# A change to a kernel

A Trainium2 kernel in Tile. Each change is traced through the code before it is run; then its result is given, and at the end why.

## The inputs

From the reference program:

~~~python
kernel_name = 'mk_perceiver_d1_seqx_r2_5fee95'
~~~

The reference program's inputs, by name, type and shape:

~~~text
x: float32 [32, 64, 512]
ctx_1024: float32 [32, 1601, 512]
mask_BxS2_bk0: bool [32, 1601]
L0_xattn_rms_scale: float32 [512]
L0_xattn_q_w: float32 [4, 512, 128]
L0_xattn_kv_w: float32 [2, 1, 512, 128]
L0_xattn_out_w: float32 [4, 128, 512]
L0_attn_WQ: float32 [512, 512]
L0_attn_WK: float32 [512, 512]
L0_attn_WV: float32 [512, 512]
L0_attn_WO: float32 [512, 512]
L0_ffn_W_fc: float32 [2048, 512]
L0_ffn_ln_w: float32 [2048]
L0_ffn_ln_b: float32 [2048]
L0_ffn_W_proj: float32 [512, 2048]
~~~

## The kernel

This version passes the check below. Parts that the changes do not touch are left out, as marked.

~~~python
from contextlib import ExitStack
import numpy as np
import concourse.bass as bass
import concourse.tile as tile
from concourse import mybir
# ... lines 6 to 11 stand in the diff
ALU = mybir.AluOpType
AX = mybir.AxisListType
PSUM = bass.MemoryType.PSUM
P = 128
B, T, D = 32, 64, 512
S = 1601
NT = B * T // P
DC = D // P
NH, HD = 4, 128
MASK_FILL = -2.3819763e38
# ... lines 22 to 31 stand in the diff
def perceiver_kernel(ctx: ExitStack, tc: tile.TileContext, a: dict, out: bass.AP):
    nc = tc.nc
    x_in = a["x"].rearrange("b t d -> (b t) d")
    out2 = out.rearrange("b t d -> (b t) d")
    mem = a["ctx_1024"]
    const = ctx.enter_context(tc.tile_pool(name="const", bufs=1))
    xpool = ctx.enter_context(tc.tile_pool(name="xres", bufs=1))
    small = ctx.enter_context(tc.tile_pool(name="small", bufs=4))
    norm = ctx.enter_context(tc.tile_pool(name="norm", bufs=2))
    ident = const.tile([P, P], F32, name="ident")
    make_identity(nc, ident)
    ones = const.tile([P, P], F32, name="ones")
    nc.vector.memset(ones, 1.0)
# ... lines 45 to 50 stand in the diff
        mv = small.tile([P, 2], F32, tag="mv", name=f"mv_{name}")
        nc.vector.bn_aggr(mv, stats)
        rs = small.tile([P, 1], F32, tag="rs", name=f"rs_{name}")
        nc.vector.tensor_scalar(rs, mv[:, 1:2], gain, eps, ALU.mult, ALU.add)
        nc.gpsimd.tensor_tensor(rs, rs, neghalf[:, 0:1], ALU.pow)
# ... lines 56 to 64 stand in the diff
        p2 = st.enter_context(tc.tile_pool(name="p2", bufs=2))
        p1 = st.enter_context(tc.tile_pool(name="p1", bufs=1))
        ps_kv = st.enter_context(tc.tile_pool(name="ps_kv", bufs=3, space=PSUM))
        ps_lg = st.enter_context(tc.tile_pool(name="ps_lg", bufs=2, space=PSUM))
        ps_m = st.enter_context(tc.tile_pool(name="ps_m", bufs=2, space=PSUM))
# ... lines 70 to 76 stand in the diff
            src = a["ctxT"][b].rearrange("(c p) s -> p c s", p=P)
            nc.sync.dma_start(ct[:, :, :w], src[:, :, s0 : s0 + w])
            cts[b, k] = ct
        def load_long(b, c0):
            ids = range(c0, min(NC, c0 + 2))
            nat = natp.tile([P, 2, D], F32, tag="nat", name=f"nat_{b}_{c0}")
            if rows(ids[-1]) == P:
                src = mem[b, c0 * P : (ids[-1] + 1) * P, :]
                nc.sync.dma_start(nat, src.rearrange("(c p) d -> p c d", p=P))
# ... lines 86 to 88 left out
        def squares(b, c0):
            if c0 == 0:
                msqs[b] = small.tile([P, NC], F32, tag="msq", name=f"msq_{b}")
                rstds[b] = small.tile([P, NC], F32, tag="rstd", name=f"rstd_{b}")
            nat = nats.pop((b, c0))
            for j, c in enumerate(range(c0, min(NC, c0 + 2))):
                n = rows(c)
                sq = p1.tile([P, D], F32, tag="sq", name=f"sq_{b}_{c}")
                nc.scalar.activation(
                    sq[:n], nat[:n, j, :], AF.Square, accum_out=msqs[b][:n, c : c + 1]
                )
        def inverse_rms(b, c0, c1):
            n = rows(c1 - 1) if c1 - c0 == 1 else P
            m, r = msqs[b][:n, c0:c1], rstds[b][:n, c0:c1]
# ... lines 103 to 120 stand in the diff
        nc.scalar.dma_start(ksin, a["ksin"])
# ... lines 122 to 146 stand in the diff
                kTs[b] = p2.tile([P, S], F32, tag="kT", name=f"kT_{b}")
# ... lines 148 to 154 stand in the diff
            at = slice(s0, s0 + w)
            nc.vector.tensor_tensor(t[:H, :w], ps[H:, :w], ksin[H:, at], ALU.mult)
            nc.vector.tensor_tensor(t[H:, :w], ps[:H, :w], ksin[:H, at], ALU.mult)
            nc.vector.tensor_tensor(u[:, :w], ps[:, :w], kcos[:, at], ALU.mult)
            nc.gpsimd.tensor_tensor(kTs[b][:, at], u[:, :w], t[:, :w], ALU.add)
        def values(b, k):
            w = SPANS[k][1]
            if k == 0:
                vs[b] = p2.tile([P, NC, HD], F32, tag="v", name=f"v_{b}")
            ct = cts.pop((b, k))
# ... lines 165 to 171 stand in the diff
            vTs[b, k] = vT
        def values_turned(b, k):
            vT, v, r = vTs.pop((b, k)), vs[b], rstds[b]
            tp = ps_m.tile([P, 4, HD], F32, tag="mm", name=f"vt_{b}_{k}")
            c0 = SPANS[k][0] // P
            ids = range(c0, c0 + 3 if k < 3 else NC)
            for j, c in enumerate(ids):
                n = rows(c)
                nc.tensor.transpose(tp[:n, j, :], vT[:, j * P : j * P + n], ident)
            nc.vector.tensor_tensor(
                v[:, c0 : c0 + 3, :],
                tp[:, :3, :],
                r[:, c0 : c0 + 3].unsqueeze(2).to_broadcast([P, 3, HD]),
                ALU.mult,
            )
            if k == 3:
                n = rows(NC - 1)
# ... lines 189 to 226 stand in the diff
            for c0 in range(0, NC, 2):
                ps = ps_lg.tile([P, 2, NQ], F32, tag="lg", name=f"ps_{b}_{c0}")
                lg = lgp.tile([P, 2, NQ], F32, tag="lg", name=f"lg_{b}_{c0}")
                ids = range(c0, min(NC, c0 + 2))
                for j, c in enumerate(ids):
                    n = rows(c)
                    nc.tensor.matmul(
                        ps[:n, j, :], kT[:, c * P : c * P + n], qT, start=True, stop=True
                    )
                for j, c in enumerate(ids):
                    n = rows(c)
                    nc.vector.tensor_scalar(
                        lg[:n, j, :],
                        ps[:n, j, :],
                        r[:n, c : c + 1],
                        bias[:n, b, c : c + 1],
                        ALU.mult,
                        ALU.add,
                    )
                n, m = rows(ids[-1]), len(ids)
                if c0 == 2:
                    nc.vector.tensor_tensor(mx, lgs[b][0], lg, ALU.max)
                elif c0 > 2:
                    nc.vector.tensor_tensor(mx[:n, :m], mx[:n, :m], lg[:n, :m], ALU.max)
                lgs[b].append(lg)
            nc.vector.tensor_tensor(mx[:, 0], mx[:, 0], mx[:, 1], ALU.max)
            mxs[b] = mx
        def exponentials(b):
            mx = mxs.pop(b)
            tp = ps_m.tile([P, 2, P], F32, tag="mm", name=f"mt_{b}")
            for j in range(2):
                nc.tensor.transpose(tp[:, j, :], mx[:, 0, j * P : (j + 1) * P], ident)
            top = small.tile([P, 2], F32, tag="top", name=f"top_{b}")
# ... lines 260 to 263 left out
            mb = ps_m.tile([P, NQ], F32, tag="mm", name=f"mb_{b}")
# ... lines 265 to 273 left out
        def attend(b):
            lg, v = lgs.pop(b), vs.pop(b)
            enc = ps_e.tile([P, NQ], F32, tag="enc", name=f"enc_{b}")
            for c in range(NC):
                n = rows(c)
                nc.tensor.matmul(
                    enc, v[:n, c, :], lg[c // 2][:n, c % 2, :], start=(c == 0), stop=(c == NC - 1)
                )
            tot = p2.tile([P, 2, NQ], F32, tag="tot", name=f"tot_{b}")
            nc.gpsimd.tensor_tensor(tot, lg[0], lg[1], ALU.add)
            for i in range(2, len(lg)):
                m = min(2, NC - 2 * i)
                n = rows(2 * i + m - 1)
                nc.gpsimd.tensor_tensor(tot[:n, :m], tot[:n, :m], lg[i][:n, :m], ALU.add)
            nc.gpsimd.tensor_tensor(tot[:, 0], tot[:, 0], tot[:, 1], ALU.add)
            sums = ps_m.tile([P, NQ], F32, tag="mm", name=f"sums_{b}")
            nc.tensor.matmul(sums, ones, tot[:, 0], start=True, stop=True)
            inv = p2.tile([P, NQ], F32, tag="inv", name=f"inv_{b}")
            nc.vector.reciprocal(inv, sums)
            t, s = b // 2, b % 2
            if s == 0:
                encTs[t] = p2.tile([P, NH, P], F32, tag="encT", name=f"encT_{t}")
            nc.vector.tensor_tensor(
                encTs[t][:, :, s * T : (s + 1) * T],
                enc.rearrange("p (h t) -> p h t", h=NH),
                inv.rearrange("p (h t) -> p h t", h=NH),
                ALU.mult,
            )
        def cross_out(t):
            encT = encTs.pop(t)
            o = ps_m.tile([P, D], F32, tag="mm", name=f"xo_{t}")
            for h in range(NH):
                nc.tensor.matmul(
                    o, encT[:, h, :], wo[:, h, :], start=(h == 0), stop=(h == NH - 1)
                )
            nc.vector.tensor_tensor(xs[t], o, xs[t], ALU.add)
# ... lines 310 to 320 left out
        for b in range(B):
            ahead = list(range(0, NC, 2)) if b + 1 < B else []
            for k in range(4):
                if b + 1 < B:
# ... lines 325 to 328 left out
                if b + 1 < B:
                    load_wide(b + 1, k)
                    for c0 in ahead[2 * k : 2 * k + 2]:
                        squares(b + 1, c0)
                if k == 0 and b > 0:
# ... lines 334 to 343 stand in the diff
            if b > 0:
                attend(b - 1)
            values_turned(b, 3)
            logits(b)
            if b > 0 and b % 2 == 0:
                cross_out(b // 2 - 1)
# ... lines 350 to 355 stand in the diff
        def piece(j, why):
            r = raw.tile([P, D], F32, tag="raw", name=f"raw_{why}_{name}_{j}")
            nc.sync.dma_start(r, dram(j))
            return r
        def gamma():
            part = small.tile([P, m], F32, tag="absum", name=f"absum_{name}")
            for j in range(m):
                nc.vector.tensor_reduce(
                    part[:, j : j + 1], piece(j, "g"), AX.X, ALU.add, apply_absolute_value=True
# ... lines 365 to 367 left out
            tot = psum.tile([P, D], F32, tag="mm", name=f"abstot_{name}")
# ... lines 369 to 372 left out
            nc.vector.tensor_scalar(thr[:, 1:2], thr[:, 0:1], -1.0, None, ALU.mult)
        def quarter(k):
            for j in range(k * m // 4, (k + 1) * m // 4):
                r = piece(j, "q")
                w = out[0][:, j, :]
                nc.vector.tensor_scalar(w, r, thr[:, 1:2], None, ALU.is_lt)
                nc.vector.scalar_tensor_tensor(
                    w, r, thr[:, 0:1], w.bitcast(F32), ALU.is_gt, ALU.subtract
                )
        return gamma, out.append, quarter
# ... lines 383 to 403 stand in the diff
            lambda j: a["W_fcT"][j // 4 * P : (j // 4 + 1) * P, j % 4 * D : (j % 4 + 1) * D],
            FC,
            FF * D,
            ps_m,
            raw,
            "fc",
        )
        f_ready(wf.rearrange("p c (k f) -> p (c k) f", f=D))
        p_gamma, p_ready, p_quarter = ternary(
            lambda j: a["W_projT"][j * P : (j + 1) * P, :], FC, FF * D, ps_m, raw, "proj"
        )
        def normed(g):
            xT = p2.tile([P, DC, GT * P], F32, tag="xT", name=f"axT_{g}")
            for t in range(GT):
                xn = centred(xs[g * GT + t], 1.0, 1e-5, f"a{g}_{t}")
                tp = ps_m.tile([P, DC, P], F32, tag="mm", name=f"atp_{g}_{t}")
# ... lines 420 to 423 left out
        made = {}
        def heads(g, xT):
# ... lines 426 to 429 left out
            def turned(w, dst, m, copy):
                ps = ps_m.tile([P, GT * P], F32, tag="mm", name=f"a{w}_{g}_{m}")
# ... lines 432 to 442 left out
                turned("WK", KT, i, nc.vector.tensor_copy)
                ps = ps_m.tile([P, D], F32, tag="mm", name=f"aV_{g}_{i}")
# ... lines 445 to 454 left out
        def scores(g, t, QT, KT):
# ... lines 456 to 475 left out
            nc.vector.tensor_reduce(mx, sh, AX.X, ALU.max)
            nc.gpsimd.tensor_tensor(
                sh, sh, mx.unsqueeze(2).to_broadcast([P, HEADS, P]), ALU.subtract
            )
            nc.scalar.activation(s, s, AF.Exp)
            tot = small.tile([P, HEADS], F32, tag="atot", name=f"atot_{g}_{t}")
            nc.vector.tensor_reduce(tot, sh, AX.X, ALU.add)
            nc.vector.reciprocal(tot, tot)
            nc.vector.tensor_tensor(
                sh, sh, tot.unsqueeze(2).to_broadcast([P, HEADS, P]), ALU.mult
# ... lines 486 to 492 stand in the diff
                    nc.tensor.transpose(tp[:, r, :], s[:, r, m, :], ident)
                eng = nc.vector.tensor_copy if m % 2 else nc.scalar.copy
                eng(pT[:, 4 * m : 4 * m + 4, :], tp)
            po = ps_o.tile([P, DC, P], F32, tag="po", name=f"po_{g}_{t}")
            for m in range(DC):
# ... lines 498 to 509 left out
        def self_out(g, t, oT):
            ps = ps_m.tile([P, D], F32, tag="mm", name=f"aout_{g}_{t}")
# ... lines 512 to 517 left out
        xT = normed(0)
        for _ in heads(0, xT):
# ... lines 520 to 522 left out
        xT = normed(1)
        pending = None
        for i in range(NT):
            g, t = i // GT, i % GT
            if t == 0 and g + 1 < NT // GT:
                steps = heads(g + 1, xT)
            if g + 1 < NT // GT:
                next(steps)
            after = None
            if i + 1 < NT:
                after = scores((i + 1) // GT, (i + 1) % GT, *made[(i + 1) // GT][:2])
            if pending:
                self_out(*pending)
            pending = (g, t, mix(g, t, s, made[g][2]))
            s = after
            if i == 2 * GT:
                p_gamma()
            if t == GT - 1:
                f_quarter(g)
# ... lines 542 to 548 stand in the diff
        ft = st.enter_context(tc.tile_pool(name="ft", bufs=3))
        ps_m = st.enter_context(tc.tile_pool(name="fs_m", bufs=2, space=PSUM))
        ps_t = st.enter_context(tc.tile_pool(name="fs_t", bufs=2, space=PSUM))
        ps_y = st.enter_context(tc.tile_pool(name="fs_y", bufs=GT, space=PSUM))
        wp = fw.tile([P, FC, D], F32R, name="wp")
        lnw = fw.tile([P, FC], F32, name="lnw")
        lnb = fw.tile([P, FC], F32, name="lnb")
        nc.scalar.dma_start(lnw, a["ln_w"])
        nc.scalar.dma_start(lnb, a["ln_b"])
        p_ready(wp)
        def hidden(t):
            xn = centred(xs[t], 1.0, 1e-5, f"f{t}")
            tp = ps_t.tile([P, DC, P], F32, tag="tp", name=f"ftp_{t}")
            for c in range(DC):
                nc.tensor.transpose(tp[:, c, :], xn[:, c * P : (c + 1) * P], ident)
            hi = fx.tile([P, DC, P], F32R, tag="fxh", name=f"fxh_{t}")
            lo = fx.tile([P, DC, P], F32R, tag="fxl", name=f"fxl_{t}")
            halves(hi, lo, tp)
            h = fg.tile([P, FF], F32, tag="h", name=f"h_{t}")
            stats = small.tile([P, 4, 6], F32, tag="fstats", name=f"fstats_{t}")
            for k in range(4):
                cols = slice(k * D, (k + 1) * D)
                ps = ps_m.tile([P, D], F32, tag="mm", name=f"fh_{t}_{k}")
                for i, part in enumerate((hi, lo)):
                    for c in range(DC):
                        nc.tensor.matmul(
                            ps,
                            part[:, c, :],
                            wf[:, c, cols],
# ... lines 578 to 580 left out
                nc.scalar.activation(h[:, cols], ps, AF.Gelu)
                nc.vector.bn_stats(stats[:, k, :], h[:, cols])
            mv = small.tile([P, 2], F32, tag="fmv", name=f"fmv_{t}")
            nc.vector.bn_aggr(mv, stats.rearrange("p k s -> p (k s)"))
            rs = small.tile([P, 1], F32, tag="frs", name=f"frs_{t}")
            nc.vector.tensor_scalar(rs, mv[:, 1:2], 1e-5, None, ALU.add)
            nc.gpsimd.tensor_tensor(rs, rs, neghalf[:, 0:1], ALU.pow)
            nc.vector.tensor_scalar(h, h, mv[:, 0:1], rs, ALU.subtract, ALU.mult)
            return h
        def turned(g, c, hs):
            tp = ps_t.tile([P, GT, P], F32, tag="tp", name=f"htp_{g}_{c}")
            for t in range(GT):
                nc.tensor.transpose(tp[:, t, :], hs[t][:, c * P : (c + 1) * P], ident)
            hT = ft.tile([P, GT, P], F32, tag="hT", name=f"hT_{g}_{c}")
            nc.scalar.activation(
                hT, tp, AF.Identity, scale=lnw[:, c : c + 1], bias=lnb[:, c : c + 1]
            )
            hi = ft.tile([P, GT, P], F32R, tag="hTh", name=f"hTh_{g}_{c}")
            lo = ft.tile([P, GT, P], F32R, tag="hTl", name=f"hTl_{g}_{c}")
            halves(hi, lo, hT)
            return hi, lo
        hs = []
        for t in range(GT):
            hs.append(hidden(t))
            p_quarter(t)
        for g in range(NT // GT):
            after = []
            ys = [ps_y.tile([P, D], F32, tag="y", name=f"y_{g}_{t}") for t in range(GT)]
            ahead = [turned(g, 0, hs), turned(g, 1, hs)]
            for c in range(FC):
# ... lines 611 to 613 left out
                for t in range(GT):
                    for i, part in enumerate(parts):
# ... lines 616 to 618 left out
                            wp[:, c, :],
                            start=(c == 0 and i == 0),
                            stop=(c == FC - 1 and i == 1),
                        )
                if c in (0, 4, 8, 11) and g + 1 < NT // GT:
                    after.append(hidden((g + 1) * GT + len(after)))
# ... lines 625 to 632 stand in the diff
    timescale = np.float32(10000.0) ** freq
# ... lines 634 to 639 stand in the diff
    q, k = np.arange(P)[:, None], np.arange(P)[None, :]
    seen = (q // T == k // T) & (k <= q)
    made = {
        "kcos": kc.T,
        "ksin": ks.T,
# ... lines 645 to 650 stand in the diff
    import concourse.bacc as bacc
    from concourse.bass_utils import run_bass_kernel_spmd
    given = {n: np.asarray(v) for n, v in inputs.items()}
    arrays = {n: given[n] for n in (
        "x", "ctx_1024", "L0_xattn_q_w", "L0_xattn_kv_w", "L0_xattn_out_w",
        "L0_attn_WQ", "L0_attn_WK", "L0_attn_WV", "L0_attn_WO",
    )}
# ... lines 658 to 663 stand in the diff
    arrays["ln_w"] = given["L0_ffn_ln_w"].reshape(FC, P).T
    arrays["ln_b"] = given["L0_ffn_ln_b"].reshape(FC, P).T
    arrays.update(constants())
    arrays = {n: np.ascontiguousarray(v) for n, v in arrays.items()}
    nc = bacc.Bacc("TRN2", target_bir_lowering=False, num_devices=1)
    aps = {
        n: nc.dram_tensor(f"in_{n}_dram", v.shape, mybir.dt.from_np(v.dtype), kind="ExternalInput").ap()
        for n, v in arrays.items()
# ... lines 672 to 677 left out
~~~

## The check

Each version is built for the chip and then run in the instruction-level simulator with its race detector on. The run must end, and the outputs must be finite and agree with the reference within bounds. A version can fail by a data race, a semaphore race, a deadlock, NaN or inf, wrong values, a read of memory that it has not written, or a refusal by the build. The simulator fills memory that was never written with NaN and refuses most reads of bytes that still belong to an earlier tile. Tile gives a tile its slot at its first write; tiles of one tag take their slots in the order in which the code first writes them, while other ready work may be reordered; a deadlock over slots is found when the kernel is built.

## Change 1, to the kernel above

~~~diff
--- before.py
+++ after.py
@@ -6,6 +6,7 @@
 from concourse._compat import with_exitstack
 from concourse.masks import make_identity
 F32 = mybir.dt.float32
+I32 = mybir.dt.int32
 F32R = mybir.dt.float32r
 U8 = mybir.dt.uint8
 AF = mybir.ActivationFunctionType
@@ -22,10 +23,16 @@
 HEADS, DK = 16, 32
 CAUSAL_FILL = -3.0e38
 FF = 2048
+GT = 4
+GT = 4
 FC = FF // P
 NC = -(-S // P)
 NQ = NH * T
 SPANS = [(0, 3 * P), (3 * P, 3 * P), (6 * P, 3 * P), (9 * P, S - 9 * P)]
+CAPS = [4] * 5 + [3] * 14 + [2] * 9 + [1] * 4
+ORDER = [r for pair in zip(range(B // 2), range(B - 1, 0, -1)) for r in pair]
+CAP = [CAPS[r] for r in ORDER]
+WIN = max(CAPS)
 def rows(c):
     return min(P, S - c * P)
 @with_exitstack
@@ -45,6 +52,8 @@
     neghalf = const.tile([P, HEADS], F32, name="neghalf")
     nc.vector.memset(neghalf, -0.5)
     xs = [xpool.tile([P, D], F32, tag=f"x{t}", name=f"x{t}") for t in range(NT)]
+    wf = const.tile([P, DC, FF], F32R, name="wf")
+    qT_all = wf.bitcast(F32).rearrange("p c (s h t) -> p (c s) h t", h=NH, t=T)
     def centred(src, gain, eps, name):
         stats = small.tile([P, 6], F32, tag="stats", name=f"stats_{name}")
         nc.vector.bn_stats(stats, src)
@@ -56,9 +65,333 @@
         xn = norm.tile([P, D], F32, tag="xn", name=f"xn_{name}")
         nc.vector.tensor_scalar(xn, src, mv[:, 0:1], rs, ALU.subtract, ALU.mult)
         return xn
+    H = HD // 2
+    wkv = const.tile([P, DC, 2, HD], F32, name="wkv")
+    wo = const.tile([P, NH, D], F32, name="wo")
+    turned_probs = wo.rearrange("p h (k q) -> p (h k) q", q=P)
+    ints = const.tile([1, B + 1], I32, name="ints")
     with ExitStack() as st:
+        q1 = st.enter_context(tc.tile_pool(name="q1", bufs=1))
+        q2 = st.enter_context(tc.tile_pool(name="q2", bufs=2))
+        q4 = st.enter_context(tc.tile_pool(name="q4", bufs=4))
+        qs_t = st.enter_context(tc.tile_pool(name="qs_t", bufs=2, space=PSUM))
+        qs_q = st.enter_context(tc.tile_pool(name="qs_q", bufs=4, space=PSUM))
+        qs_r = st.enter_context(tc.tile_pool(name="qs_r", bufs=1, space=PSUM))
+        wq = q1.tile([P, DC, NH, HD], F32, name="wq")
+        scale1 = q1.tile([P, DC], F32, name="scale1")
+        qcos = q1.tile([P, T], F32, name="qcos")
+        qsin = q1.tile([P, T], F32, name="qsin")
+        m8 = q1.tile([P, B, NC], U8, name="m8")
+        table = q1.tile([B, 5, B], F32, name="table")
+        steps = q1.tile([B, NC], F32, name="steps")
+        raws = {}
+        def fetch(t):
+            raws[t] = q4.tile([P, D], F32, tag="xraw", name=f"xraw_{t}")
+            nc.sync.dma_start(raws[t], x_in[t * P : (t + 1) * P, :])
+        nc.scalar.dma_start(scale1, a["rms"])
+        fetch(0)
+        for h in range(NH):
+            (nc.sync if h % 2 else nc.scalar).dma_start(
+                wq[:, :, h, :], a["L0_xattn_q_w"][h].rearrange("(c p) h -> p c h", p=P)
+            )
+        fetch(1)
+        nc.scalar.dma_start(m8, a["maskE"])
+        nc.sync.dma_start(qcos, a["qcos"])
+        nc.sync.dma_start(qsin, a["qsin"])
+        nc.scalar.dma_start(table, a["rank"])
+        nc.scalar.dma_start(steps, a["steps"])
+        fetch(2)
+        fetch(3)
+        for k in range(2):
+            nc.scalar.dma_start(
+                wkv[:, :, k], a["L0_xattn_kv_w"][k, 0].rearrange("(c p) h -> p c h", p=P)
+            )
+        nc.scalar.dma_start(wo, a["L0_xattn_out_w"].rearrange("n h d -> h n d"))
+        nc.vector.tensor_scalar(scale1, scale1, 1.0, None, ALU.add)
+        def query_input(g):
+            xT = q2.tile([P, DC, 2 * P], F32, tag="xT", name=f"xT_{g}")
+            for i in range(2):
+                t = 2 * g + i
+                xn = centred(raws.pop(t), 1.0 + 1e-6, 1e-11, f"q{t}")
+                tp = qs_t.tile([P, DC, P], F32, tag="tp", name=f"tpq_{t}")
+                for c in range(DC):
+                    nc.tensor.transpose(tp[:, c, :], xn[:, c * P : (c + 1) * P], ident)
+                nc.scalar.copy(xT[:, :, i * P : (i + 1) * P], tp)
+                if t + 4 < NT:
+                    fetch(t + 4)
+            return xT
+        def queries(g, xT):
+            for h in range(NH):
+                ps = qs_q.tile([P, 4, T], F32, tag="q", name=f"q_{g}_{h}")
+                for c in range(DC):
+                    nc.tensor.matmul(
+                        ps.rearrange("p b t -> p (b t)"),
+                        wq[:, c, h, :],
+                        xT[:, c, :],
+                        start=(c == 0),
+                        stop=(c == DC - 1),
+                    )
+                t = q2.tile([P, 4, T], F32, tag="rt", name=f"rtq_{g}_{h}")
+                u = q2.tile([P, 4, T], F32, tag="ru", name=f"ruq_{g}_{h}")
+                wide = lambda v: v.unsqueeze(1).to_broadcast([v.shape[0], 4, T])
+                nc.vector.tensor_tensor(t[:H], ps[H:], wide(qsin[H:]), ALU.mult)
+                nc.vector.tensor_tensor(t[H:], ps[:H], wide(qsin[:H]), ALU.mult)
+                nc.vector.tensor_tensor(u, ps, wide(qcos), ALU.mult)
+                nc.gpsimd.tensor_tensor(qT_all[:, 4 * g : 4 * g + 4, h, :], u, t, ALU.add)
+        def ranks():
+            mf = q1.tile([P, B, NC], F32, name="mf")
+            nc.vector.tensor_copy(mf, m8)
+            count = qs_r.tile([P, B, NC], F32, tag="r", name="count")
+            flat = lambda v: v.rearrange("p b c -> p (b c)")
+            nc.tensor.matmul(flat(count[:B]), ones[:, :B], flat(mf), start=True, stop=True)
+            tiles = q1.tile([B, B, NC], F32, name="tiles")
+            nc.vector.scalar_tensor_tensor(
+                tiles, count[:B], 0.0, steps.unsqueeze(1).to_broadcast([B, B, NC]), ALU.is_gt, ALU.mult
+            )
+            need = q1.tile([B, B], F32, name="need")
+            nc.vector.tensor_reduce(need, tiles, AX.X, ALU.max)
+            key = q1.tile([B, B], F32, name="key")
+            nc.vector.scalar_tensor_tensor(key, need, float(B), table[:, 0], ALU.mult, ALU.add)
+            own = q1.tile([B, B], F32, name="own")
+            nc.vector.tensor_tensor(own, key, table[:, 1], ALU.mult)
+            mine = q1.tile([B, 1], F32, name="mine")
+            nc.vector.tensor_reduce(mine, own, AX.X, ALU.add)
+            above = q1.tile([B, B], F32, name="above")
+            nc.vector.tensor_scalar(above, key, mine, None, ALU.is_gt)
+            rank = q1.tile([B, 1], F32, name="rank")
+            nc.vector.tensor_reduce(rank, above, AX.X, ALU.add)
+            here = q1.tile([B, B], F32, name="here")
+            nc.vector.tensor_scalar(here, table[:, 2], rank, None, ALU.is_equal)
+            placed = qs_r.tile([P, 2, B], F32, tag="r", name="placed")
+            nc.tensor.matmul(placed[:1, 0], mine, here, start=True, stop=True)
+            nc.tensor.matmul(placed[:1, 1], table[:, 3, 0:1], here, start=True, stop=True)
+            fits = q1.tile([1, 2, B], F32, name="fits")
+            nc.vector.tensor_tensor(fits[:, 0], placed[:1, 0], table[:1, 4], ALU.is_lt)
+            nc.vector.tensor_scalar(fits[:, 1], placed[:1, 0], float(B), None, ALU.is_ge)
+            fit = q1.tile([1, 1], F32, name="fit")
+            nc.vector.tensor_reduce(fit, fits.rearrange("p k b -> p (k b)"), AX.X, ALU.min)
+            nc.vector.tensor_copy(ints[:, :B], placed[:1, 1])
+            nc.vector.tensor_copy(ints[:, B:], fit)
+        xT = query_input(0)
+        for c in range(DC):
+            (nc.gpsimd if c % 2 else nc.vector).tensor_scalar(
+                wq[:, c], wq[:, c], scale1[:, c : c + 1], None, ALU.mult
+            )
+        for g in range(B // 4):
+            after = query_input(g + 1) if g + 1 < B // 4 else None
+            queries(g, xT)
+            if g == 0:
+                ranks()
+                for c in range(DC):
+                    nc.gpsimd.tensor_scalar(
+                        wkv[:, c], wkv[:, c], scale1[:, c : c + 1], None, ALU.mult
+                    )
+            xT = after
+    def sequence(i, engine=mybir.EngineType.SP):
+        return nc.values_load(
+            ints[:, i : i + 1],
+            engines=[engine],
+            min_val=0,
+            max_val=B - 1,
+            skip_runtime_bounds_check_because="a permutation of the sequences, made by ranking them",
+        )
+    def cross_last(weights):
+        st = ExitStack()
+        late2 = st.enter_context(tc.tile_pool(name="late2", bufs=2))
+        late3 = st.enter_context(tc.tile_pool(name="late3", bufs=3))
+        ctp = st.enter_context(tc.tile_pool(name="ctp", bufs=3))
+        natp = st.enter_context(tc.tile_pool(name="natp", bufs=3))
+        p1 = st.enter_context(tc.tile_pool(name="p1", bufs=1))
+        p2 = st.enter_context(tc.tile_pool(name="p2", bufs=2))
+        p3 = st.enter_context(tc.tile_pool(name="p3", bufs=3))
+        ps_lg = st.enter_context(tc.tile_pool(name="ps_lg", bufs=1, space=PSUM))
+        ps_pt = st.enter_context(tc.tile_pool(name="ps_pt", bufs=2, space=PSUM))
+        ps_e = st.enter_context(tc.tile_pool(name="ps_e", bufs=1, space=PSUM))
+        ps_m = st.enter_context(tc.tile_pool(name="ps_m", bufs=1, space=PSUM))
+        ps_kv = st.enter_context(tc.tile_pool(name="ps_kv", bufs=2, space=PSUM))
+        kcos = p1.tile([P, WIN, HD], F32, name="kcos4")
+        ksin = p1.tile([P, WIN, HD], F32, name="ksin4")
+        cts, nats, m8s, biases, rstds, kns, vs, krs, kTs = {}, {}, {}, {}, {}, {}, {}, {}, {}
+        qss, probs, encTs = {}, {}, {}
+        def load(i):
+            v, c = sequence(i), CAP[i]
+            at = slice(S - c * P, S)
+            ct = ctp.tile([P, DC, WIN * P], F32, tag="ct", name=f"ct_{i}")
+            src = a["ctxT"][bass.ds(v, 1)].rearrange("b (c p) s -> p (b c) s", p=P)
+            nc.sync.dma_start(ct[:, :, : c * P], src[:, :, at])
+            cts[i] = ct
+            for j in range(0, c, 2):
+                n = min(2, c - j)
+                nat = natp.tile([P, 2, D], F32, tag="nat", name=f"nat_{i}_{j}")
+                src = mem[bass.ds(v, 1), S - (c - j) * P : S - (c - j - n) * P, :]
+                nc.sync.dma_start(nat[:, :n], src.rearrange("b (c p) d -> p (b c) d", p=P))
+                nats[i, j] = nat
+            m8s[i] = p3.tile([P, WIN * P], U8, tag="m8", name=f"m8_{i}")
+            nc.sync.dma_start(
+                m8s[i][:, : c * P], a["mask"][bass.ds(v, 1), at].to_broadcast([P, c * P])
+            )
+            t, half = i // 2, slice(i % 2 * T, i % 2 * T + T)
+            nc.sync.dma_start(xs[t][half, :], a["x"][bass.ds(v, 1)].rearrange("b t d -> (b t) d"))
+        def fetch_queries(i):
+            v = sequence(i)
+            qs = late3.tile([P, NQ], F32, tag="qs", name=f"qs_{i}")
+            nc.sync.dma_start(qs, qT_all[:, bass.ds(v, 1)].rearrange("p b h t -> p (b h t)"))
+            qss[i] = qs
+        def squares(i):
+            c = CAP[i]
+            ms = small.tile([P, WIN], F32, tag="ms", name=f"ms_{i}")
+            r = small.tile([P, WIN], F32, tag="rstd", name=f"rstd_{i}")
+            for j in range(c):
+                nat = nats[i, j // 2 * 2]
+                sq = p1.tile([P, D], F32, tag="sq", name=f"sq_{i}_{j}")
+                nc.scalar.activation(
+                    sq, nat[:, j % 2, :], AF.Square, accum_out=ms[:, j : j + 1]
+                )
+            nc.vector.tensor_scalar(r[:, :c], ms[:, :c], 1.0 / D, 1e-6, ALU.mult, ALU.add)
+            nc.gpsimd.tensor_tensor(r[:, :c], r[:, :c], neghalf[:, :c], ALU.pow)
+            rstds[i] = r
+            bias = p3.tile([P, WIN * P], F32, tag="bias", name=f"bias_{i}")
+            nc.gpsimd.tensor_scalar(
+                bias[:, : c * P], m8s.pop(i)[:, : c * P], -1.0, -MASK_FILL, ALU.add, ALU.mult
+            )
+            biases[i] = bias
+        def project(i, j):
+            if j == 0:
+                kns[i] = p2.tile([P, WIN, HD], F32, tag="kn", name=f"kn_{i}")
+                vs[i] = late3.tile([P, WIN, HD], F32, tag="v", name=f"v_{i}")
+            ps = ps_kv.tile([P, 2, HD], F32, tag="kv", name=f"kv_{i}_{j}")
+            for c in range(DC):
+                nc.tensor.matmul(
+                    ps.rearrange("p k h -> p (k h)"),
+                    cts[i][:, c, j * P : (j + 1) * P],
+                    wkv[:, c].rearrange("p k h -> p (k h)"),
+                    start=(c == 0),
+                    stop=(c == DC - 1),
+                )
+            r = rstds[i][:, j : j + 1]
+            nc.scalar.activation(kns[i][:, j, :], ps[:, 0], AF.Copy, scale=r)
+            nc.scalar.activation(vs[i][:, j, :], ps[:, 1], AF.Copy, scale=r)
+        def rotate(i):
+            c = CAP[i]
+            kn = kns.pop(i)[:, :c]
+            co, si = kcos[:, WIN - c :], ksin[:, WIN - c :]
+            u = p1.tile([P, WIN, HD], F32, tag="ru", name=f"ru_{i}")
+            t = p1.tile([P, WIN, HD], F32, tag="rt", name=f"rt_{i}")
+            kr = p2.tile([P, WIN, HD], F32, tag="kr", name=f"kr_{i}")
+            nc.gpsimd.tensor_tensor(u[:, :c], kn, co, ALU.mult)
+            nc.vector.tensor_tensor(t[:, :c, :H], kn[:, :, H:], si[:, :, H:], ALU.mult)
+            nc.vector.tensor_tensor(t[:, :c, H:], kn[:, :, :H], si[:, :, :H], ALU.mult)
+            nc.gpsimd.tensor_tensor(kr[:, :c], u[:, :c], t[:, :c], ALU.add)
+            krs[i] = kr
+        def turn_keys(i):
+            c, kr = CAP[i], krs.pop(i)
+            tp = ps_m.tile([P, WIN * P], F32, tag="mm", name=f"kt_{i}")
+            for j in range(c):
+                nc.tensor.transpose(tp[:, j * P : (j + 1) * P], kr[:, j, :], ident)
+            kTs[i] = p2.tile([P, WIN * P], F32, tag="kT", name=f"kT_{i}")
+            nc.vector.tensor_copy(kTs[i][:, : c * P], tp[:, : c * P])
+        def logits(i):
+            n, qs, kT, bias = CAP[i] * P, qss.pop(i), kTs.pop(i), biases.pop(i)
+            ps = ps_lg.tile([P, 2, WIN * P], F32, tag="lg", name=f"lgp_{i}")
+            pr = late3.tile([P, 2, WIN * P], F32, tag="pr", name=f"pr_{i}")
+            for k in range(2):
+                nc.tensor.matmul(
+                    ps[:, k, :n], qs[:, k * P : (k + 1) * P], kT[:, :n], start=True, stop=True
+                )
+            top = small.tile([P, 2], F32, tag="top", name=f"top_{i}")
+            tot = small.tile([P, 2], F32, tag="tot", name=f"tot_{i}")
+            for k in range(2):
+                nc.vector.tensor_tensor_reduce(
+                    pr[:, k, :n],
+                    ps[:, k, :n],
+                    bias[:, :n],
+                    1.0,
+                    CAUSAL_FILL,
+                    ALU.add,
+                    ALU.max,
+                    top[:, k : k + 1],
+                )
+            nc.vector.tensor_scalar(top, top, -1.0, None, ALU.mult)
+            for k in range(2):
+                nc.scalar.activation(
+                    pr[:, k, :n],
+                    pr[:, k, :n],
+                    AF.Exp,
+                    bias=top[:, k : k + 1],
+                    accum_out=tot[:, k : k + 1],
+                )
+            nc.vector.reciprocal(tot, tot)
+            for k in range(2):
+                nc.vector.tensor_scalar(
+                    pr[:, k, :n], pr[:, k, :n], tot[:, k : k + 1], None, ALU.mult
+                )
+            probs[i] = pr
+        def turn_probs(i):
+            c, pr = CAP[i], probs.pop(i)
+            pT = late2.tile([P, WIN, NQ], F32, tag="pT", name=f"pT_{i}")
+            for j in range(0, c, 2):
+                n = min(2, c - j)
+                tp = ps_pt.tile([P, 2, NQ], F32, tag="pt", name=f"pt_{i}_{j}")
+                for l in range(n):
+                    at = slice((j + l) * P, (j + l + 1) * P)
+                    for k in range(2):
+                        nc.tensor.transpose(tp[:, l, k * P : (k + 1) * P], pr[:, k, at], ident)
+                eng = nc.scalar.copy if j else nc.vector.tensor_copy
+                eng(pT[:, j : j + n], tp[:, :n])
+            return pT
+        def attend(i, pT):
+            c, v = CAP[i], vs.pop(i)
+            enc = ps_e.tile([P, NQ], F32, tag="enc", name=f"enc_{i}")
+            for j in range(c):
+                nc.tensor.matmul(enc, v[:, j, :], pT[:, j, :], start=(j == 0), stop=(j == c - 1))
+            t, s = i // 2, i % 2
+            if s == 0:
+                encTs[t] = late2.tile([P, NH, P], F32, tag="encT", name=f"encT_{t}")
+            nc.scalar.copy(
+                encTs[t][:, :, s * T : (s + 1) * T], enc.rearrange("p (h t) -> p h t", h=NH)
+            )
+        def cross_out(t):
+            encT = encTs.pop(t)
+            o = ps_m.tile([P, D], F32, tag="mm", name=f"xo_{t}")
+            for h in range(NH):
+                nc.tensor.matmul(
+                    o, encT[:, h, :], wo[:, h, :], start=(h == 0), stop=(h == NH - 1)
+                )
+            nc.vector.tensor_tensor(xs[t], o, xs[t], ALU.add)
+        load(0)
+        nc.sync.dma_start(kcos, a["kcos4"])
+        nc.sync.dma_start(ksin, a["ksin4"])
+        load(1)
+        squares(0)
+        for i in range(B + 2):
+            if i + 2 < B:
+                load(i + 2)
+            if i < B:
+                fetch_queries(i)
+                for j in range(CAP[i] - 1):
+                    project(i, j)
+            if 0 < i <= B:
+                turn_keys(i - 1)
+            if i < B:
+                project(i, CAP[i] - 1)
+                cts.pop(i)
+                rotate(i)
+            if i + 1 < B:
+                squares(i + 1)
+            pT = turn_probs(i - 2) if i > 1 else None
+            if 0 < i <= B:
+                logits(i - 1)
+            if i > 1:
+                attend(i - 2, pT)
+            if i > 2 and i % 2:
+                cross_out((i - 3) // 2)
+            if i == 8:
+                weights()
+        st.close()
+    def cross_all():
+        st = ExitStack()
         cw = st.enter_context(tc.tile_pool(name="cw", bufs=1))
-        ctp = st.enter_context(tc.tile_pool(name="ctp", bufs=5))
+        ctp = st.enter_context(tc.tile_pool(name="ctp", bufs=3))
         natp = st.enter_context(tc.tile_pool(name="natp", bufs=3))
         lgp = st.enter_context(tc.tile_pool(name="lgp", bufs=10))
         p3 = st.enter_context(tc.tile_pool(name="p3", bufs=3))
@@ -70,7 +403,7 @@
         ps_e = st.enter_context(tc.tile_pool(name="ps_e", bufs=1, space=PSUM))
         H = HD // 2
         cts, nats, msqs, rstds = {}, {}, {}, {}
-        kTs, vTs, vs, lgs, mxs, qTs, encTs = {}, {}, {}, {}, {}, {}, {}
+        kTs, vTs, vs, lgs, mxs, encTs = {}, {}, {}, {}, {}, {}
         def load_wide(b, k):
             s0, w = SPANS[k]
             ct = ctp.tile([P, DC, SPANS[-1][1]], F32, tag="ct", name=f"ct_{b}_{k}")
@@ -103,18 +436,6 @@
             nc.vector.tensor_scalar(r, m, 1.0 / D, 1e-6, ALU.mult, ALU.add)
             nc.gpsimd.tensor_tensor(r, r, neghalf[:n, : c1 - c0], ALU.pow)
         load_wide(0, 0)
-        scale1 = cw.tile([P, DC], F32, name="scale1")
-        nc.scalar.dma_start(scale1, a["rms"])
-        nc.vector.tensor_scalar(scale1, scale1, 1.0, None, ALU.add)
-        wkv = cw.tile([P, 2, DC, HD], F32, name="wkv")
-        for k in range(2):
-            nc.scalar.dma_start(
-                wkv[:, k], a["L0_xattn_kv_w"][k, 0].rearrange("(c p) h -> p c h", p=P)
-            )
-        for c in range(DC):
-            nc.vector.tensor_scalar(
-                wkv[:, :, c], wkv[:, :, c], scale1[:, c : c + 1], None, ALU.mult
-            )
         kcos = cw.tile([P, S], F32, name="kcos")
         ksin = cw.tile([P, S], F32, name="ksin")
         nc.scalar.dma_start(kcos, a["kcos"])
@@ -122,25 +443,12 @@
         for c0 in range(0, 4, 2):
             load_long(0, c0)
         load_wide(0, 1)
-        for t in range(2):
+        for t in range(NT):
             nc.scalar.dma_start(xs[t], x_in[t * P : (t + 1) * P, :])
-        wq = cw.tile([P, DC, NH, HD], F32, name="wq")
-        for h in range(NH):
-            nc.scalar.dma_start(
-                wq[:, :, h, :], a["L0_xattn_q_w"][h].rearrange("(c p) h -> p c h", p=P)
-            )
-        for c in range(DC):
-            nc.gpsimd.tensor_scalar(wq[:, c], wq[:, c], scale1[:, c : c + 1], None, ALU.mult)
-        qcos = cw.tile([P, T], F32, name="qcos")
-        qsin = cw.tile([P, T], F32, name="qsin")
-        nc.scalar.dma_start(qcos, a["qcos"])
-        nc.scalar.dma_start(qsin, a["qsin"])
         m8 = cw.tile([P, B, NC], U8, name="m8")
         nc.scalar.dma_start(m8, a["maskT"])
         bias = cw.tile([P, B, NC], F32, name="bias")
         nc.gpsimd.tensor_scalar(bias, m8, -1.0, -MASK_FILL, ALU.add, ALU.mult)
-        wo = cw.tile([P, NH, D], F32, name="wo")
-        nc.scalar.dma_start(wo, a["L0_xattn_out_w"].rearrange("n h d -> h n d"))
         def keys(b, k):
             s0, w = SPANS[k]
             if k == 0:
@@ -148,7 +456,7 @@
             ps = ps_kv.tile([P, 512], F32, tag="kv", name=f"pk_{b}_{k}")
             for c in range(DC):
                 nc.tensor.matmul(
-                    ps[:, :w], wkv[:, 0, c], cts[b, k][:, c, :w], start=(c == 0), stop=(c == DC - 1)
+                    ps[:, :w], wkv[:, c, 0], cts[b, k][:, c, :w], start=(c == 0), stop=(c == DC - 1)
                 )
             t = p2.tile([P, SPANS[-1][1]], F32, tag="rt", name=f"rt_{b}_{k}")
             u = p2.tile([P, SPANS[-1][1]], F32, tag="ru", name=f"ru_{b}_{k}")
@@ -165,7 +473,7 @@
             ps = ps_kv.tile([P, 512], F32, tag="kv", name=f"pv_{b}_{k}")
             for c in range(DC):
                 nc.tensor.matmul(
-                    ps[:, :w], wkv[:, 1, c], ct[:, c, :w], start=(c == 0), stop=(c == DC - 1)
+                    ps[:, :w], wkv[:, c, 1], ct[:, c, :w], start=(c == 0), stop=(c == DC - 1)
                 )
             vT = p2.tile([P, SPANS[-1][1]], F32, tag="vT", name=f"vT_{b}_{k}")
             nc.scalar.copy(vT[:, :w], ps[:, :w])
@@ -189,38 +497,8 @@
                 nc.scalar.activation(
                     v[:n, NC - 1, :], tp[:n, 3, :], AF.Copy, scale=r[:n, NC - 1 : NC]
                 )
-        def queries(g):
-            xT = p1.tile([P, DC, 2 * P], F32, tag="xT", name=f"xT_{g}")
-            for i in range(2):
-                t = 2 * g + i
-                if t > 1:
-                    nc.sync.dma_start(xs[t], x_in[t * P : (t + 1) * P, :])
-                xn = centred(xs[t], 1.0 + 1e-6, 1e-11, f"q{t}")
-                tp = ps_m.tile([P, DC, P], F32, tag="mm", name=f"tpq_{t}")
-                for c in range(DC):
-                    nc.tensor.transpose(tp[:, c, :], xn[:, c * P : (c + 1) * P], ident)
-                nc.scalar.copy(xT[:, :, i * P : (i + 1) * P], tp)
-            qT = p2.tile([P, 4, NH, T], F32, tag="qT", name=f"qT_{g}")
-            for h in range(NH):
-                ps = ps_m.tile([P, 4, T], F32, tag="mm", name=f"q_{g}_{h}")
-                for c in range(DC):
-                    nc.tensor.matmul(
-                        ps.rearrange("p b t -> p (b t)"),
-                        wq[:, c, h, :],
-                        xT[:, c, :],
-                        start=(c == 0),
-                        stop=(c == DC - 1),
-                    )
-                t = p2.tile([P, 4, T], F32, tag="rt", name=f"rtq_{g}_{h}")
-                u = p2.tile([P, 4, T], F32, tag="ru", name=f"ruq_{g}_{h}")
-                wide = lambda v: v.unsqueeze(1).to_broadcast([v.shape[0], 4, T])
-                nc.vector.tensor_tensor(t[:H], ps[H:], wide(qsin[H:]), ALU.mult)
-                nc.vector.tensor_tensor(t[H:], ps[:H], wide(qsin[:H]), ALU.mult)
-                nc.vector.tensor_tensor(u, ps, wide(qcos), ALU.mult)
-                nc.gpsimd.tensor_tensor(qT[:, :, h, :], u, t, ALU.add)
-            qTs[g] = qT
         def logits(b):
-            qT = qTs[b // 4][:, b % 4].rearrange("p h t -> p (h t)")
+            qT = qT_all[:, b].rearrange("p h t -> p (h t)")
             kT, r = kTs.pop(b), rstds.pop(b)
             mx = p2.tile([P, 2, NQ], F32, tag="mx", name=f"mx_{b}")
             lgs[b] = []
@@ -334,10 +612,6 @@
                     exponentials(b - 1)
                 if k > 0:
                     values_turned(b, k - 1)
-                if k == 1 and b % 4 == 0 and b == 0:
-                    queries(0)
-                if k == 1 and b % 4 == 3 and b + 1 < B:
-                    queries(b // 4 + 1)
             if b + 1 < B:
                 inverse_rms(b + 1, 0, NC - 1)
                 inverse_rms(b + 1, NC - 1, NC)
@@ -350,6 +624,7 @@
         exponentials(B - 1)
         attend(B - 1)
         cross_out(NT - 1)
+        st.close()
     def ternary(dram, m, n_elem, psum, raw, name):
         out = []
         thr = const.tile([P, 2], F32, tag=f"thr_{name}", name=f"thr_{name}")
@@ -383,21 +658,17 @@
     def halves(hi, lo, src):
         nc.vector.tensor_copy(hi, src)
         nc.vector.tensor_tensor(lo, src, hi.bitcast(F32), ALU.subtract)
-    wfp = ctx.enter_context(tc.tile_pool(name="wfp", bufs=1))
-    raw = ctx.enter_context(tc.tile_pool(name="raw", bufs=3))
-    wf = wfp.tile([P, DC, FF], F32R, name="wf")
-    GT = 4
-    with ExitStack() as st:
+    def self_attention(raw, ws):
+        st = ExitStack()
         aw = st.enter_context(tc.tile_pool(name="aw", bufs=1))
         p2 = st.enter_context(tc.tile_pool(name="a2", bufs=2))
-        p1 = st.enter_context(tc.tile_pool(name="a1", bufs=1))
         ps_m = st.enter_context(tc.tile_pool(name="as_m", bufs=3, space=PSUM))
         ps_s = st.enter_context(tc.tile_pool(name="as_s", bufs=4, space=PSUM))
         ps_o = st.enter_context(tc.tile_pool(name="as_o", bufs=1, space=PSUM))
-        ws = {}
         for k in ("WQ", "WK", "WV", "WO"):
-            ws[k] = aw.tile([P, DC, D], F32, tag=k, name=k)
-            nc.sync.dma_start(ws[k], a[f"L0_attn_{k}"].rearrange("(c p) d -> p c d", p=P))
+            if k not in ws:
+                ws[k] = aw.tile([P, DC, D], F32, tag=k, name=k)
+                nc.sync.dma_start(ws[k], a[f"L0_attn_{k}"].rearrange("(c p) d -> p c d", p=P))
         cmask = aw.tile([P, P], F32, name="cmask")
         nc.sync.dma_start(cmask, a["cmask"])
         f_gamma, f_ready, f_quarter = ternary(
@@ -486,7 +757,7 @@
             )
             return s
         def mix(g, t, s, V):
-            pT = p1.tile([P, HEADS, P], F32, tag="apT", name=f"apT_{g}_{t}")
+            pT = turned_probs
             for m in range(DC):
                 tp = ps_m.tile([P, 4, P], F32, tag="mm", name=f"aptp_{g}_{t}_{m}")
                 for r in range(4):
@@ -542,7 +813,10 @@
                 if g + 2 < NT // GT:
                     xT = normed(g + 2)
         self_out(*pending)
-    with ExitStack() as st:
+        st.close()
+        return p_ready, p_quarter
+    def feed_forward(p_ready, p_quarter, store):
+        st = ExitStack()
         fw = st.enter_context(tc.tile_pool(name="fw", bufs=1))
         fx = st.enter_context(tc.tile_pool(name="fx", bufs=2))
         fg = st.enter_context(tc.tile_pool(name="fg", bufs=8))
@@ -625,8 +899,42 @@
             for t in range(GT):
                 i = g * GT + t
                 nc.vector.tensor_tensor(xs[i], ys[t], xs[i], ALU.add)
-                nc.sync.dma_start(out2[i * P : (i + 1) * P, :], xs[i])
+                store(i)
             hs = after
+        st.close()
+    fits = nc.values_load(
+        ints[:, B:],
+        min_val=0,
+        max_val=1,
+        skip_runtime_bounds_check_because="the result of a comparison",
+    )
+    def rest(ws, store):
+        with ExitStack() as st:
+            raw = st.enter_context(tc.tile_pool(name="raw", bufs=3))
+            feed_forward(*self_attention(raw, ws), store)
+    def store_ranked(t):
+        for i in (2 * t, 2 * t + 1):
+            half = slice(i % 2 * T, i % 2 * T + T)
+            nc.sync.dma_start(
+                out[bass.ds(sequence(i), 1)].rearrange("b t d -> (b t) d"), xs[t][half, :]
+            )
+    def store_plain(t):
+        nc.sync.dma_start(out2[t * P : (t + 1) * P, :], xs[t])
+    with tc.If(fits > 0) as ways:
+        with ExitStack() as st:
+            early = st.enter_context(tc.tile_pool(name="early", bufs=1))
+            ws = {}
+            def weights():
+                for k in ("WQ", "WK"):
+                    ws[k] = early.tile([P, DC, D], F32, tag=k, name=k)
+                    nc.sync.dma_start(
+                        ws[k], a[f"L0_attn_{k}"].rearrange("(c p) d -> p c d", p=P)
+                    )
+            cross_last(weights)
+            rest(ws, store_ranked)
+    with ways.Else():
+        cross_all()
+        rest({}, store_plain)
 def rotary(positions):
     half = HD // 2
     freq = np.float32(2.0 / HD) * np.arange(half, dtype=np.float32)
@@ -634,6 +942,16 @@
     rad = positions.astype(np.float32)[:, None] / timescale
     cos, sin = np.cos(rad), np.sin(rad)
     return np.concatenate([cos, cos], 1), np.concatenate([sin, -sin], 1)
+def by_tile(table):
+    return table[S - WIN * P :].reshape(WIN, P, HD).transpose(1, 0, 2)
+def ranking_table():
+    t = np.zeros((B, 5, B))
+    t[:, 0] = B - 1 - np.arange(B)
+    t[:, 1] = np.eye(B)
+    t[:, 2] = ORDER
+    t[:, 3] = np.arange(B)[:, None]
+    t[:, 4] = B * (np.array(CAP) + 1)
+    return t
 def constants():
     kc, ks = rotary(np.arange(S))
     qc, qs = rotary(S + np.arange(T))
@@ -645,6 +963,10 @@
         "qcos": qc.T * HD**-0.5,
         "qsin": qs.T * HD**-0.5,
         "cmask": np.where(seen, 0.0, CAUSAL_FILL),
+        "kcos4": by_tile(kc),
+        "ksin4": by_tile(ks),
+        "rank": ranking_table(),
+        "steps": np.tile(np.arange(1, NC + 1), (B, 1)),
     }
     return {n: np.ascontiguousarray(v, dtype=np.float32) for n, v in made.items()}
 def kernel(**inputs):
@@ -658,6 +980,9 @@
     arrays["ctxT"] = given["ctx_1024"].transpose(0, 2, 1)
     padded = np.pad(given["mask_BxS2_bk0"], ((0, 0), (0, NC * P - S)))
     arrays["maskT"] = padded.reshape(B, NC, P).transpose(2, 0, 1)
+    ends = np.pad(given["mask_BxS2_bk0"], ((0, 0), (NC * P - S, 0)))
+    arrays["maskE"] = ends.reshape(B, NC, P)[:, ::-1].transpose(2, 0, 1)
+    arrays["mask"] = given["mask_BxS2_bk0"]
     arrays["rms"] = given["L0_xattn_rms_scale"].reshape(DC, P).T
     arrays["W_fcT"] = given["L0_ffn_W_fc"].T
     arrays["W_projT"] = given["L0_ffn_W_proj"].T
~~~

### Trace

1. Hunks in order.
   - Header: adds `I32`, a repeated `GT = 4`, and `CAPS`, `ORDER`, `CAP`, `WIN = 4`.
   - `const`: gains `wf` (moved from pool `wfp`), `wkv`, `wo`, `ints`. `qT_all` is a view of `wf`; `turned_probs` is a view of `wo`.
   - New query phase: pools `q1`, `q2`, `q4`, PSUM `qs_t`, `qs_q`, `qs_r`; `ranks()` fills `ints`.
   - New `cross_last(weights)`: ten or so pools, dynamic DMAs through `sequence(i)`.
   - `cross_all`: `ctp` drops from 5 to 3; the wq/wkv/wo/rms loads and `queries` go; keys and values index `wkv[:, c, 0]` and `wkv[:, c, 1]`.
   - Self-attention: becomes a function; `ws` may come from outside; `mix` uses `turned_probs`; pool `a1` goes.
   - Feed-forward: becomes a function with `store`.
   - Tail: `values_load(fits)`, `tc.If`/`Else`, pool `early` around the whole first branch.
   - Host: four tables, `maskE` and `mask`.

2. Ranking. `CAPS` has 5+14+9+4 = 32 entries. `ORDER` is (0,31),(1,30)…(15,16), a permutation. `key = need*32 + (31 - r)` is unique per sequence, so `rank` is a permutation. `placed[:1, 0]` is the key at position i and `placed[:1, 1]` the sequence number. `key < 32*(CAP+1)` holds exactly when need ≤ CAP, and `ALU.is_ge` against 32 requires need ≥ 1. The two matmuls into `placed` each start a group in one bank. The Trainium skill (PSUM) says such a start clears bits, not data, and the columns are disjoint, so the first result stays. This closes.

3. Views. `wf` has 4·2048 elements per partition. With h=4, t=64, s is 8, so `(c s)` is 32 = B. `wo` gives 4·4 = 16 blocks of 128, equal to HEADS. `queries` writes all 32 rows of `qT_all` (g = 0..7) before either branch. `mix` uses `wo` bytes only after the cross phase. Both views belong to their parent tile, so the dependency tracking sees them. Whether a build check on F32R operands objects to an F32 write into `wf` cannot be read from the code.

4. PSUM. Query phase: 2+4+1 = 7 banks. `cross_last`: `lg` [2,512] fp32 is 2 banks, plus `pt` 2, `enc` 1, `mm` 1, `kv` 2 = 8. Feed-forward: 2+2+4 = 8. All fit.

5. `cross_last` loops. Trip 0: `load(2)` is the third `ct`, and `ctp` has 3. `load(0)` takes two `nat` tiles (CAP 4) and `load(1)` one (CAP 1), so `natp` is exactly full before `squares(0)`. Middle trip, where adjacent caps are 3 and 3: `load(i+2)` wants two tiles while two of i+1 are unsquared. The second DMA waits for `squares(i+1)` on ScalarE. That needs `nat` of i+1, loaded earlier on SP, and ScalarE's earlier work needs nothing queued behind this DMA: `fetch_queries(i)` is first consumed by `logits(i)` in the next trip. No cycle. `v` lives from trip i to i+2, three tiles in `late3`. Last trip i = 33: `attend(31)`, then `cross_out(15)`. This closes.

6. Is the window arithmetic right? `kcos[:, WIN - c:]` at tile j is the table row for token S-(c-j)·128, which is what `ct` and `nat` hold. A masked token gets -2.38e38, whose exponential is 0, so omitted masked tiles change nothing. `t[:, :c, :H]` takes `kn[H:]` times `si[H:]`, as the old rotation did. The values agree.

7. `cross_all` with `ctp` at 3. The order of keys and values against loads lies partly in left-out lines. `ct` is released by PE matmuls alone; no printed line shows a cycle. Space in this phase: 32768 + 4096 + 8192 + 132 enter `const`, while wq, wkv, wo, small rotary tables, `xT`, `qT` and two `ct` slots leave; the sum falls slightly.

8. `cross_last` space, bytes per partition. Persistent, without the two small `thr` tiles: `ident` 512, `ones` 512, `neghalf` 64, `wf` 32768, `wkv` 4096, `wo` 8192, `ints` 132, `xs` 16·2048 = 32768, `norm` 2·2048 = 4096. Sum 83140. Local: `late2` 12288, `late3` 21504, `ctp` 24576, `natp` 12288, `p1` 10240, `p2` 12288, `p3` 7680; sum 100864. With `early` 2·8192 = 16384 the total is 200388 plus `small`. The Trainium skill (SBUF) gives 224 KiB active and about 208 KiB usable, 212992 bytes. It fits.

9. Does feed-forward still fit in the first branch? `rest(ws, store_ranked)` is inside the same `with ExitStack() as st:` as `early = st.enter_context(...)`, so `early` stays open through `feed_forward`, as does `raw`. Feed-forward pools: `wp` 16·512·4 = 32768; `lnw` and `lnb` 128; `fx` 2 tags·2·2048 = 8192; `fg` 8·(2048·4) = 65536; `ft` 3 tags·3·2048 = 18432. Sum 125056. `raw` 3·2048 = 6144. `early` 16384. Persistent 83140. Total 125056+6144+16384+83140 = 230724, without `small`. That exceeds about 208 KiB by about 17,900 bytes, and also exceeds the full 224 KiB, 229376.

10. Is that count consistent with the passing version? There, persistent was 37952, plus `wf` 32768, `raw` 6144 and feed-forward 125056, which is 201920; it fits below 212992 with `small` on top. The growth is `wkv` 4096 + `wo` 8192 + `ints` 132 + `early` 16384 = 28804, and 201920 + 28804 = 230724. The counts agree.

11. Could anything lower it? `cross_last` closes its pools with `st.close()`, but that is its own stack; the self-attention pools close too, and none of these is in the sum of step 9. `const` is held to the end by `ctx`. WQ and WK are dead after attention, yet their pool is not closed. Even the Else branch, with `early` absent, reaches 214340 before `small`, still above 212992. Both branches are built, whichever the data takes.

12. Weighing. The dynamic loads, ranking and rotations trace correctly. An F32 write into an F32R tile is a possible complaint of the builder. The SBUF total in feed-forward under `early` is an overflow on every schedule, independent of inputs, and is met when addresses are assigned. The forecast is that the build refuses the kernel for lack of SBUF space; the remaining doubt is whether the allocator reuses the bytes of finished tiles across open pools.

Verdict before the run: the build refuses it (chance of passing: 12 in 100).

### Result

The version was refused by the build.

~~~text
ValueError: Not enough space for pool "fg" with 64 kb per partition, max_allocated=0 in MemoryType.SB. There was 61.6875 kb per partition left
  Pool allocated at kernel.py:822
  line 1000, in kernel: perceiver_kernel(tc, aps, out)
~~~

## Trying a fix

Steps 9 and 11 found it: with `early` still open, `fg` needs 64 KiB and 61.6875 remain; `ft` would need 18 more. The shortfall, 20.3125 KiB, exceeds the 16 of `early`, so the repair also reuses dead bytes, those of `wo`, in both branches.

~~~diff
--- before.py
+++ after.py
@@ -866,5 +866,5 @@
             for t in range(GT):
                 nc.tensor.transpose(tp[:, t, :], hs[t][:, c * P : (c + 1) * P], ident)
-            hT = ft.tile([P, GT, P], F32, tag="hT", name=f"hT_{g}_{c}")
+            hT = turned_probs[:, c % 4 * GT : c % 4 * GT + GT, :]
             nc.scalar.activation(
                 hT, tp, AF.Identity, scale=lnw[:, c : c + 1], bias=lnb[:, c : c + 1]
@@ -909,8 +909,8 @@
         skip_runtime_bounds_check_because="the result of a comparison",
     )
-    def rest(ws, store):
-        with ExitStack() as st:
-            raw = st.enter_context(tc.tile_pool(name="raw", bufs=3))
-            feed_forward(*self_attention(raw, ws), store)
+    def rest(ws, store, raw, held):
+        quarters = self_attention(raw, ws)
+        held.close()
+        feed_forward(*quarters, store)
     def store_ranked(t):
         for i in (2 * t, 2 * t + 1):
@@ -922,6 +922,7 @@
         nc.sync.dma_start(out2[t * P : (t + 1) * P, :], xs[t])
     with tc.If(fits > 0) as ways:
-        with ExitStack() as st:
-            early = st.enter_context(tc.tile_pool(name="early", bufs=1))
+        with ExitStack() as st, ExitStack() as held:
+            raw = st.enter_context(tc.tile_pool(name="raw", bufs=3))
+            early = held.enter_context(tc.tile_pool(name="early", bufs=1))
             ws = {}
             def weights():
@@ -932,8 +933,10 @@
                     )
             cross_last(weights)
-            rest(ws, store_ranked)
+            rest(ws, store_ranked, raw, held)
     with ways.Else():
         cross_all()
-        rest({}, store_plain)
+        with ExitStack() as st, ExitStack() as held:
+            raw = st.enter_context(tc.tile_pool(name="raw", bufs=3))
+            rest({}, store_plain, raw, held)
 def rotary(positions):
     half = HD // 2
~~~

Closing `early` returns 16384 bytes and taking `hT` from `turned_probs` 6144, against 20800 missing, so 1728 remain in either branch. `raw` opens below `early`, which keeps the closing order nested; `cross_last` then holds 6144 more and keeps about 3392 spare. `hT` turns through four slots of `wo`, dead by then. A fault in the dynamic transfers or in the F32 writes into `wf`, hidden by the refusal, is the main remaining risk. Chance of passing: 62 in 100.

The patched version was refused by the build.

~~~text
DOES NOT COMPILE: [INTERNAL_ERROR] [NCC_INLA001] Unhandled exception with message: === BIR verification failed ===
Reason: Instruction output is consumed by FP32r matmult I-5931 but is not rounded to FP32r
Instruction: I-227
Opcode: TensorTensor
Instruction Source: (TensorTensor: I-227)Source Kernel "kernel:"File "kernel.py",line 140
Output index: 0
Argument AP:
Access Pattern: [[8192,128],[256,4],[1,64]]
Offset: 0
Memory Location: {wf_92}@SB<0,17600>(128x32768)#Internal DebugInfo: <wf_92||[128, 4, 2048]>
[cut]
~~~

### A second try, on top of the first

The SBUF refusal is gone; the complaint that step 12 held possible, hidden until now, shows. The verifier names `wf`, 32768 bytes per partition, and an output pattern of 4 blocks of 64 with step 256 = `NH` * `T`: the add in `queries` into `qT_all`, a plain F32 view of `wf`. The FP32r matmuls of `hidden` read the same tile as `wf[:, c, cols]`, and the add's write into it must be rounded. The change set this off by laying the queries there. Rounding them would cost precision, and a second 32768 bytes of SBUF do not fit in the cross phase, so the queries need another home. A DRAM tile supplies it: `fetch_queries` already reads by DMA, and `cross_all` needs one load per sequence. The view of `wo` stays, being F32 throughout.

~~~diff
--- before.py
+++ after.py
@@ -54,5 +54,6 @@
     xs = [xpool.tile([P, D], F32, tag=f"x{t}", name=f"x{t}") for t in range(NT)]
     wf = const.tile([P, DC, FF], F32R, name="wf")
-    qT_all = wf.bitcast(F32).rearrange("p c (s h t) -> p (c s) h t", h=NH, t=T)
+    dram_pool = ctx.enter_context(tc.tile_pool(name="dram", bufs=1, space=bass.MemoryType.DRAM))
+    qT_all = dram_pool.tile([P, B, NH, T], F32, name="qT_all")
     def centred(src, gain, eps, name):
         stats = small.tile([P, 6], F32, tag="stats", name=f"stats_{name}")
@@ -138,5 +139,6 @@
                 nc.vector.tensor_tensor(t[H:], ps[:H], wide(qsin[:H]), ALU.mult)
                 nc.vector.tensor_tensor(u, ps, wide(qcos), ALU.mult)
-                nc.gpsimd.tensor_tensor(qT_all[:, 4 * g : 4 * g + 4, h, :], u, t, ALU.add)
+                nc.gpsimd.tensor_tensor(u, u, t, ALU.add)
+                nc.sync.dma_start(qT_all[:, 4 * g : 4 * g + 4, h, :], u)
         def ranks():
             mf = q1.tile([P, B, NC], F32, name="mf")
@@ -499,5 +501,6 @@
                 )
         def logits(b):
-            qT = qT_all[:, b].rearrange("p h t -> p (h t)")
+            qT = p1.tile([P, NQ], F32, tag="qT", name=f"qT_{b}")
+            nc.sync.dma_start(qT, qT_all[:, b].rearrange("p h t -> p (h t)"))
             kT, r = kTs.pop(b), rstds.pop(b)
             mx = p2.tile([P, 2, NQ], F32, tag="mx", name=f"mx_{b}")
~~~

Only `p_ready`-style rounded writes of `ternary` then reach `wf`, so the verifier's complaint falls away. `cross_all` gains 1024 bytes in `p1`; its printed pools and what the first version can have left over stay below the limit by about 1200. The queries keep full F32 values. Risks are the ordering of the DRAM tile between its stores and the reads at a run-time index, and a later fault in the ranked branch that the two refusals hid. Chance of passing: 62 in 100.

The patched version passed the check.

The run confirms that the closed `early`, the reused `wo` and the DRAM queries build and pass together; none was tested alone, nor on a chip. The patch cures both faults for the check. It gives up SBUF-resident queries: each store and load passes through DRAM, and `cross_all` has one `qT` slot. Try 2's "`p_ready`-style" should name `f_quarter`, which writes `wf`; its spare of about 1200 rests on left-out lines.

## Why change 1 failed

Pools open together share one budget per partition, and a pool counts until it is closed, even when its tiles are dead; the message bears this out, and the Trainium skill (SBUF) gives the size. Before the change the cross phase's weights closed with their pools; after it `wkv`, `wo` and, in the first branch, `early` are still open when `fg` opens. The second rule, from the verifier: an arithmetic write (here a `TensorTensor`) into a tile that an FP32r matmul reads must be rounded to FP32r. Earlier, the queries had a plain F32 tile of their own.

On a chip. The build refuses this version, so no program exists and nothing reaches a chip.

The trace in hindsight. The forecast was right. Step 9 decided it, and steps 10 and 11 checked its sum. The refusal settles the closing doubt of step 12: bytes of finished tiles in open pools were not reclaimed. The trace did not say which pool fails first.

The Else branch of step 11 would likely have been refused at `ft`; it was not run alone. The F32R doubt of steps 3 and 12 was a real second fault, which the lack of space hid until the first try. Step 3 left it open as unreadable from the code, and step 12 rated it only a possible complaint. The pass of the patched version bears out only the branch that `fits` picks for the checked inputs; their masks are not printed, and if they led to the Else branch the dynamic loads were built but not run. Step 7 rested partly on left-out lines.

To carry over. When a change moves phase-local tiles into a pool that lives to the end, or wraps later phases in a new pool's `with`, add up every pool still open at the largest later phase, not only at the phase being rewritten. When it lends a tile's bytes to another use, check also what the matmuls that read that tile demand of every writer.
